# A change to a kernel

A Trainium2 kernel in raw Bass. Each change is traced through the code before it is run; then its result is given, and at the end why.

## The inputs

From the reference program:

~~~python
kernel_name = 'mk_early_fusion_d1_tok_img1024_r4_a8685e'
~~~

The reference program's inputs, by name, type and shape:

~~~text
x: float32 [8, 256, 64, 2]
txt: float32 [8, 512, 256]
L0_tok_log_dt: float32 [256]
L0_tok_inv_A_real: float32 [256, 64]
L0_tok_A_imag: float32 [256, 64]
L0_tok_B_ri: float32 [256, 64, 2]
L0_attn_Wq: float32 [256, 1024]
L0_attn_Wk: float32 [256, 256]
L0_attn_Wv: float32 [256, 256]
L0_attn_Wo: float32 [1024, 256]
L0_ffn_Wr: float32 [256, 8]
L0_ffn_br: float32 [8]
L0_ffn_W1: float32 [8, 256, 512]
L0_ffn_b1: float32 [8, 512]
L0_ffn_W2: float32 [8, 512, 256]
L0_ffn_b2: float32 [8, 256]
~~~

## The kernel

This version passes the check below. Parts that the changes do not touch are left out, as marked.

~~~python
import math
from contextlib import ExitStack
import numpy as np
import concourse.bass as bass
from concourse import mybir
P = 128
NB, SEQ, D = 8, 768, 256
IMG, TXT = 256, 512
NS = 64
HEADS, KV, DH = 16, 4, 64
GH = HEADS // KV
TT = SEQ // P
IT = IMG // P
KC = D // P
TOK = NB * SEQ
NE, FF, TOPK = 8, 512, 2
FC = FF // P
EPS = 1e-5
LOADED = (5 * KC + 2) * 16
NIT = NB * KV
STRIDE = TOK + P
# ... lines 22 to 27 stand in the diff
I32 = mybir.dt.int32
U32 = mybir.dt.uint32
ALU = mybir.AluOpType
ACT = mybir.ActivationFunctionType
AX = mybir.AxisListType
def hold(eng, sem, value):
    eng.wait_ge(sem, value)
    eng.nop(nofuse=True)
class Tally:
    def __init__(self, eng, sem, base=0):
        self.eng, self.sem, self.base, self.n = eng, sem, base, 0
# ... lines 39 to 42 left out
    def link(self, ins):
        self.eng.wait_ge(self.sem, self.base + self.mark(ins))
def token_rows(img_d, c):
    return img_d[c].rearrange("r d -> (r d)").rearrange("(q x b) -> x q b", x=16, b=64)
def normalise_rows(v, k, x, ln, tiles):
    st, mv, ve, y, y2 = ln
    some = slice(tiles[0], tiles[-1] + 1)
    for t in tiles:
        k.mark(v.bn_stats(st[:, t, :], x[:, t, :]))
    v.wait_ge(k.sem, k.base + k.n)
    for t in tiles:
        k.mark(v.bn_aggr(mv[:, t, :], st[:, t, :]))
    v.wait_ge(k.sem, k.base + k.n)
    k.link(v.tensor_scalar(ve[:, some], mv[:, some, 1], EPS, None, ALU.add))
# ... lines 57 to 63 left out
    for t in tiles:
        last = v.tensor_scalar(x[:, t, :], x[:, t, :], mv[:, t, 0:1], y[:, t:t + 1], ALU.subtract, ALU.mult)
    return last
def vandermonde(nc, sem, io, ident, img_d, wq, wk, wv, wr, br, loaded, x0, ln, x_in, text_ready):
    AN, BN = 4, 64
    GM = NB * AN
    HH = IMG // P
# ... lines 71 to 74 left out
    with ExitStack() as ctx:
        def sb(name, shape, dt=F32):
            return ctx.enter_context(nc.sbuf_tensor(name, shape, dt))
        wre, wim = sb("wre", [P, P, BN + 1]), sb("wim", [P, P, BN + 1])
        kt = sb("kt", [P, HH * 32, BN])
# ... lines 80 to 94 left out
        sq = kt[:].rearrange("p q b -> p (q b)").rearrange("p (r x) -> p r x", r=2)
        def square(r, n):
            return sq[:, r, 0:P * n].rearrange("p (h n) -> p h n", n=n)
        ps = ctx.enter_context(nc.psum_tensor("ps_v", [P, 8, 512], F32))
# ... lines 99 to 105 left out
        with nc.Block() as block:
            @block.sync
            def _(sp):
                sp.dma_start(logdt[:], io["log_dt"].rearrange("(a p) -> p a", p=P), allow_slow_non_contiguous=True).then_inc(loaded_a, 16)
                sp.dma_start(inva[:], io["inv_A_real"].rearrange("(a p) n -> p a n", p=P)).then_inc(loaded_a, 16)
                sp.dma_start(aim[:], io["A_imag"].rearrange("(a p) n -> p a n", p=P)).then_inc(loaded_a, 16)
                sp.dma_start(bri[:], io["B_ri"].rearrange("(a p) n r -> p a n r", p=P)).then_inc(loaded_a, 16)
                for c in range(NB):
                    sp.dma_start(cnat[:, c], io["x"][c].rearrange("(a p) n r -> p a n r", p=P)).then_inc(loaded_c, 16)
                for c in range(KC):
                    rows = slice(P * c, P * c + P)
                    sp.dma_start(wv[:, c], io["Wv"][rows]).then_inc(loaded, 16)
                    for h in range(2):
                        half = slice(DH // 2 * h, DH // 2 * (h + 1))
                        for w, name in ((wk, "Wk"), (wq, "Wq")):
                            sp.dma_start(w[:, c, h].rearrange("p (x d) -> p x d", d=DH // 2),
                                         io[name][rows].rearrange("p (x d) -> p x d", d=DH)[:, :, half]).then_inc(loaded, 16)
                sp.dma_start(wr[:], io["Wr"].rearrange("(k p) n -> p k n", p=P)).then_inc(loaded, 16)
                sp.dma_start(br[:], io["br"].unsqueeze(0).to_broadcast([P, NE])).then_inc(loaded, 16)
                sp.dma_start(x0[:, IT:TT, :], io["txt"][0].rearrange("(t p) d -> p t d", p=P)).then_inc(x_in, 16)
                for q in range(4):
                    sp.wait_ge(bank_out, 2 * (q + 1))
                    for n in (q, q + 4):
                        sp.dma_start(token_rows(img_d, 0)[:, 8 * n:8 * n + 8, :], kt[0:P:NB, 8 * n:8 * n + 8, :]).then_inc(stored, 16)
                sp.wait_ge(stored, 16 * 8)
                sp.wait_ge(loaded, LOADED)
            @block.gpsimd
            def _(pool):
                pool.memset(ident[:], 0.0).then_inc(id_ready, 1)
# ... lines 135 to 138 left out
            def _(act):
# ... lines 140 to 150 left out
                for q in range(4):
                    act.wait_ge(bank_full, q + 1)
                    for n in (q, q + 4):
                        act.activation(kt[:, 8 * n:8 * n + 8, :], ps[:, n].rearrange("p (q b) -> p q b", b=BN), ACT.Copy).then_inc(bank_out, 1)
            @block.tensor
            def _(pe):
                pe.wait_ge(id_ready, 2)
                pe.wait_ge(loaded_c, 16 * NB)
                for q in range(4):
                    for k in range(4):
                        c, r = (4 * q + k) // 2, k % 2
                        last = pe.transpose(ps[:, 1 + q, P * k:P * k + P], cnat[:, c].rearrange("p a n r -> p (a n) r")[:, :, r], ident[:])
                    last.then_inc(tr_c, 1)
                pe.wait_ge(nat_ready, 1)
                b2v = b2[:].rearrange("p a n r -> p (a n) r")
                for k, src in enumerate((zre[:], zim[:], b2v[:, :, 0], b2v[:, :, 1])):
                    last = pe.transpose(ps[:, 0, P * k:P * k + P], src, ident[:])
                last.then_inc(tr_z, 1)
                pe.wait_ge(ct_ready, 4)
                for q in range(4):
                    pe.wait_ge(g_ready, q + 1)
                    for k in range(8):
                        for j in range(4):
                            h = 4 * (8 * q + k) + j
                            for n, (g, w) in enumerate(((gre, wre), (gim, wim))):
                                for half in range(2):
                                    lo = NS * half
                                    last = pe.matmul(ps[GM * j:GM * j + GM, 4 * half + q, BN * k:BN * k + BN],
                                                     g[lo:lo + NS, h].rearrange("p a c -> p (a c)"),
                                                     w[lo:lo + NS, h, 0:BN], start=(n == 0), stop=(n == 1))
                    last.then_inc(bank_full, 1)
            @block.vector
            def _(v):
# ... lines 184 to 189 left out
                link(v.tensor_scalar(kf, tk, MAGIC, None, ALU.subtract))
# ... lines 191 to 223 left out
                def cmul(ore, oim, ar, ai, br, bi):
                    n = ore.shape[2]
                    t1, t2, t3, t4 = (tm[k][:, 0:P * n].rearrange("p (h n) -> p h n", n=n) for k in range(4))
                    mark(v.tensor_tensor(t1, ar, br, ALU.mult))
                    mark(v.tensor_tensor(t2, ai, bi, ALU.mult))
                    mark(v.tensor_tensor(t3, ar, bi, ALU.mult))
                    link(v.tensor_tensor(t4, ai, br, ALU.mult))
                    mark(v.tensor_tensor(ore, t1, t2, ALU.subtract))
# ... lines 232 to 238 left out
                for stage, k in enumerate(SQUARE):
# ... lines 240 to 245 left out
                    link(v.tensor_tensor(wre[:, :, even], square(0, k // 2), square(1, k // 2), ALU.subtract))
# ... lines 247 to 253 left out
                for q in range(4):
# ... lines 255 to 258 left out
                    br, bi = (b[:, heads].unsqueeze(3).to_broadcast(shape) for b in (bare, baim))
                    mark(v.tensor_tensor(t1, br, cr, ALU.mult))
                    mark(v.tensor_tensor(t2, bi, ci, ALU.mult))
                    mark(v.tensor_tensor(t3, br, ci, ALU.mult))
                    link(v.tensor_tensor(t4, bi, cr, ALU.mult))
                    mark(v.tensor_tensor(gre[:, heads], t1, t2, ALU.add))
                    v.tensor_tensor(gim[:, heads], t4, t3, ALU.subtract).then_inc(g_ready, 1)
                    v.wait_ge(g_ready, q + 1)
                v.wait_ge(x_in, 16)
                normalise_rows(v, Tally(v, text_dve), x0, ln, range(IT, TT)).then_inc(text_ready, 1)
    return kt
def load_rows(eng, oT, oT_d, oT_in, b, q):
    oT_b = oT_d.rearrange("(b g) p h s -> b p g h s", g=KV)[b]
    for half in range(2):
# ... lines 273 to 279 stand in the diff
    NQ, NJ = P // QD, SEQ // QD
    HALFSTEPS = STEPS // 2
    RING = 4
    HH = DH // 2
    TURN = [(0, 0), (0, 1), (1, 0), (1, 1)]
    Q_JOBS = [("q", c, h) for c, h in TURN]
    K_JOBS = [("k", c, h) for c, h in TURN]
# ... lines 287 to 300 left out
    LINKS = 6
    NORMS = 2 * TT + 15
    Q_MOVES, K_MOVES, V_MOVES, V_STORES = 4, 4, NQ, NQ
    with ExitStack() as ctx:
        def sb(name, shape, dt=F32):
            return ctx.enter_context(nc.sbuf_tensor(name, shape, dt))
        table = sb("a_table", [P, 2, SEQ])
        st, mv, ve, y, y2 = ln
        xT = sb("a_xT", [P, KC, SEQ])
# ... lines 310 to 319 stand in the diff
        prob = sb("a_prob", [P, RING, SEQ])
        o = sb("a_o", [P, 2, TT, NQ, QD])
        inv_d = nc.dram_tensor("inv_d", (QD, NQ, QD), F32, kind="Internal").ap()
        q_d = nc.dram_tensor("q_d", (P, 2, SEQ), F32, kind="Internal").ap()
        v_d = nc.dram_tensor("v_d", (2, KV, QD, NQ, TT, DH), F32, kind="Internal").ap()
        S = ctx.enter_context(nc.psum_tensor("ps_s", [P, 2, 2, 512], F32))
        O = ctx.enter_context(nc.psum_tensor("ps_o", [P, NQ, 512], F32))
        table_in, norm_dve, norm_ready = sem("a_table_in"), sem("a_norm_dve"), sem("a_norm_ready")
# ... lines 328 to 387 left out
        def rotate(eng, job, c, number, scratch, made, free):
            done, base = part[job], number * LINKS
# ... lines 390 to 396 left out
            eng.wait_ge(done, base + 4)
            for f in free:
                eng.wait_ge(*f)
            eng.tensor_tensor(out[:, 0, tok], scratch[0], scratch[1], ALU.subtract).then_inc(done, 1)
            eng.tensor_tensor(out[:, 1, tok], scratch[2], scratch[3], ALU.add).then_inc(done, 1)
            eng.wait_ge(done, base + LINKS)
        def stats(eng, n, at):
            k = Tally(eng, norm_dve, n * NORMS)
# ... lines 405 to 411 left out
            if at == 0:
                eng.wait_ge(x_in, n * 32 + 32)
# ... lines 414 to 418 left out
            elif at == 2:
                eng.wait_ge(norm_dve, k.base + k.n)
                for t in range(TT):
                    k.mark(eng.bn_aggr(mv[:, t, :], st[:, t, :]))
                eng.wait_ge(norm_dve, k.base + k.n)
# ... lines 424 to 426 left out
            elif at == 3:
                eng.wait_ge(norm_dve, k.base + k.n)
# ... lines 429 to 431 left out
        with nc.Block() as block:
            @block.sync
            def _(sp):
                def load(b):
                    sp.dma_start(x[:, 0:IT, :], img_d[b].rearrange("(t p) d -> p t d", p=P)).then_inc(x_in, 16)
                    sp.dma_start(x[:, IT:TT, :], io["txt"][b].rearrange("(t p) d -> p t d", p=P)).then_inc(x_in, 16)
                def move_k(par, g):
                    for r in range(2):
                        for h in range(2):
                            at = DH * r + HH * h
# ... lines 442 to 447 left out
                def load_q(par, i):
                    hold(sp, q_stored, i * 16)
                    for r in range(2):
                        for h in range(2):
                            at = DH * r + HH * h
                            sp.dma_start(qT[at:at + HH, par], q_d[:, h, :].rearrange("(j p) s -> p j s", p=HH)).then_inc(q_in[par], 16)
                def store_v(b):
                    hold(sp, x_out, v_made(b))
                    pause(sp, v_in, (b - 1) * (KV * V_MOVES * 16))
                    for n in range(NQ):
                        sp.dma_start(v_d[b % 2, :, :, n].rearrange("g r t d -> r g t d"), vraw[QD * n:QD * n + QD]).then_inc(v_stored, 16)
                def move_v(b, g):
                    pause(sp, pv_done, (b * KV + g) * NJ)
                    hold(sp, v_stored, b * (V_STORES * 16) + V_STORES * 16)
                    for q in range(NQ):
                        sp.dma_start(vrep[QD * q:QD * q + QD], v_d[b % 2, g]).then_inc(v_in, 16)
                def move_inv(i):
                    hold(sp, inv_ready, i + 1)
                    for q in range(NQ):
                        sp.dma_start(inv_d[:, q, :], invT[QD * q:QD * q + QD, :]).then_inc(inv_stored, 16)
                    hold(sp, inv_stored, i * (16 * NQ) + 16 * NQ)
                    pause(sp, o_done, i)
                    for c in range(2):
                        sp.dma_start(invrow[DH * c:DH * c + DH].rearrange("p h t q s -> p (h t q s)"),
                                     inv_d[HALFSTEPS * c:HALFSTEPS * c + HALFSTEPS].rearrange("n q s -> (n q s)").unsqueeze(0).to_broadcast([DH, HALFSTEPS * P])).then_inc(inv_in, 16)
                def store(i):
                    hold(sp, o_done, i + 1)
                    sp.dma_start(oT_d[i], o[:].rearrange("p h t q s -> p h (t q s)")).then_inc(o_stored, 16)
                def iteration(b, g):
                    i = b * KV + g
                    if first_it(i):
                        hold(sp, x_done, IMAGE_AT + 1)
                        hold(sp, rows_stored, (NB - 1) * 16)
                        load(1)
                    if g == KV - 2 and b + 2 < NB:
                        hold(sp, x_done, job_no(b, 1, len(JOBS[1])))
                        load(b + 2)
# ... lines 485 to 502 left out
                    if not first_it(i):
                        store(i - 1)
                def next_stage():
                    hold(sp, x_out, job_no(NB, 0, 0))
                    hold(sp, part["q"], NIT * (2 * LINKS))
                    hold(sp, part["k"], NB * (2 * LINKS))
                    for par in range(2):
                        hold(sp, k_in[par], NB * 2 * (K_MOVES * 16))
                    hold(sp, q_stored, (NIT - 1) * 16)
# ... lines 512 to 517 stand in the diff
                    store(NIT - 1)
                    hold(sp, o_stored, NIT * 16)
                sp.dma_start(x[:, 0:IT, :], img_d[0].rearrange("(t p) d -> p t d", p=P)).then_inc(x_in, 16)
                sp.dma_start(table[:], io["rotary"]).then_inc(table_in, 16)
                for c in range(1, NB):
                    sp.dma_start(token_rows(img_d, c), kt[c:P:NB]).then_inc(rows_stored, 16)
                for r in (1, 0):
                    hold(sp, part["k"], (2 - r) * LINKS)
                    for h in range(2):
                        at = DH * r + HH * h
                        sp.dma_start(kT[at:at + HH, 0, :], kp[0:HH, h, HALF * r:HALF * r + HALF]).then_inc(k_in[0], 16)
                hold(sp, part["q"], 2 * LINKS)
                for j in (0, 2, 1, 3):
                    for r in range(2):
                        for h in range(2):
                            at = DH * r + HH * h
                            sp.dma_start(qT[at:at + HH, 0, j, :], qp[HH * j:HH * j + HH, h, :]).then_inc(q_first[j], 16)
                loop(sp, iteration, drain)
            @block.tensor
            def _(pe):
                def project(X, job, c, h, xn, g):
                    if job == "text":
                        for m in range(TT - IT):
                            last = pe.transpose(X[:, P * m:P * m + P], x[:, IT + m, P * c:P * c + P], ident[:])
                    elif job == "image":
                        for m in range(4):
                            last = pe.transpose(X[:, P * m:P * m + P], x[:, m % IT, P * (m // IT):P * (m // IT) + P], ident[:])
                    elif job == "n":
                        for m in range(4):
                            k, t = (4 * c + m) // TT, (4 * c + m) % TT
                            last = pe.transpose(X[:, P * m:P * m + P], x[:, t, P * k:P * k + P], ident[:])
                    elif job == "v":
                        for t in range(2):
                            tok = slice(P * (2 * c + t), P * (2 * c + t) + P)
                            for k in range(KC):
                                last = pe.matmul(X[:, KV * DH * t:KV * DH * (t + 1)], xn[:, k, tok], wv[:, k, :], start=(k == 0), stop=(k == KC - 1))
                    else:
                        for k in range(KC):
                            w = wq[:, k, h, P * g:P * g + P] if job == "q" else wk[:, k, h, :]
                            last = pe.matmul(X[:, 0:HALF], w, xn[:, k, HALF * c:HALF * c + HALF], start=(k == 0), stop=(k == KC - 1))
                    last.then_inc(x_done, 1)
                def scores(b, g, s):
# ... lines 560 to 567 left out
                    for r in range(2):
                        rows = slice(DH * r, DH * r + DH)
                        last = pe.matmul(S[:, s % 2, r, 0:HALF], qT[rows, par, 2 * hp + c, P * t:P * t + P], kT[rows, par, :], start=True, stop=True)
                    last.then_inc(scores_ready, 1)
                def values(par, j):
                    for c in range(2):
                        for q in range(NQ):
                            rows = slice(QD * q, QD * q + QD)
                            last = pe.matmul(O[DH * c:DH * c + DH, q, 0:HALF], vrep[rows, j % NQ, j // NQ, :], keys(par, c, j, rows),
                                             start=(j == 0), stop=(j == NJ - 1))
                    last.then_inc(pv_done, 1)
# ... lines 579 to 586 left out
                def iteration(b, g):
                    i = b * KV + g
                    for s in range(STEPS):
# ... lines 590 to 592 left out
                        for bb, gg, n, (job, c, h) in jobs_at(b, g, s):
                            if n < NQ and (bb or gg):
                                pe.wait_ge(o_out, (bb * KV + gg) * NQ + (n + 1 - NQ))
                            pe.wait_ge(x_out, job_no(bb, gg, n - NQ + 1))
                            if (job, c) == ("n", 0):
                                pe.wait_ge(norm_ready, bb + 2)
                            project(O[:, n % NQ], job, c, h, xT, (gg + 2) % KV)
                def drain():
                    for n in range(NJ // GROUP):
                        group(NB - 1, KV, n)
                pe.wait_ge(text_ready, 1)
                pe.wait_ge(loaded, LOADED)
                for n, (job, c, h) in enumerate(FIRST):
                    if n == IMAGE_AT:
                        pe.wait_ge(norm_ready, 1)
                    wait(pe, x_out, n if n in (2, IMAGE_AT + 1) else n - NQ + 1)
# ... lines 609 to 614 stand in the diff
                    act.wait_ge(x_done, n + 1)
                    if free:
                        act.wait_ge(*free)
                    if job == "text":
                        out = act.activation(xT[:, c, IT * P:SEQ], X, ACT.Copy)
                    elif job == "image":
                        out = act.activation(xT[:, :, 0:IT * P], X.rearrange("p (k s) -> p k s", k=KC), ACT.Copy)
                    elif job == "n":
                        out = act.activation(xT[:].rearrange("p c s -> p (c s)")[:, 4 * P * c:4 * P * (c + 1)], X, ACT.Copy)
                    elif job == "v":
                        out = act.activation(vraw[:, :, 2 * c:2 * c + 2, :].rearrange("p g t d -> p t g d"), X.rearrange("p (t g d) -> p t g d", t=2, g=KV), ACT.Copy)
                    elif job == "q":
                        out = act.activation(raw[:, c, h, :], X[:, 0:HALF], ACT.Copy, scale=DH ** -0.5)
# ... lines 628 to 630 left out
                def exps(i, par, s):
                    act.wait_ge(max_ready, i * STEPS + s + 1)
                    wait(act, t_ready, i * STEPS + s - RING + 1)
                    act.activation(prob[:, s % RING, :].rearrange("p (r k) -> p r k", r=2), S[:, s % 2, :, 0:HALF], ACT.Exp,
# ... lines 635 to 641 left out
                def copies(b, g, s):
                    for bb, gg, n, (job, c, h) in jobs_at(b, g, s):
# ... lines 644 to 650 left out
                        evacuate(O[:, n % NQ], job_no(bb, gg, n), job, c, h, free)
# ... lines 652 to 665 left out
                def drain():
                    exps(NIT - 1, 1, STEPS - 1)
                    for q in range(NQ):
                        copy_o(NIT - 1, q)
                for n, (job, c, h) in enumerate(FIRST):
                    free = (part["q"], (2 - c) * LINKS) if n >= FIRST_AT["q1"] and h == 0 else None
                    evacuate(O[:, n % NQ], n, job, c, h, free)
                loop(act, iteration, drain)
            @block.gpsimd
            def _(pool):
                scratch = [prod[:, n, :] for n in range(4)]
                def normalise(n):
                    for at in range(3, 6):
                        stats(pool, n, at)
                    hold(pool, norm_dve, n * NORMS + NORMS)
                    for t in range(TT):
                        last = pool.tensor_scalar(x[:, t, :], x[:, t, :], mv[:, t, 0:1], y[:, t:t + 1], ALU.subtract, ALU.mult)
                    last.then_inc(norm_ready, 1)
                def scale_o(i):
                    pool.wait_ge(o_out, i * NQ + NQ)
# ... lines 686 to 703 left out
            @block.vector
            def _(v):
                def maxima(i, s):
                    v.wait_ge(scores_ready, i * STEPS + s + 1)
                    v.tensor_reduce(nmax[:, s % RING:s % RING + 1], S[:, s % 2, :, 0:HALF], AX.XY, ALU.max, negate=True).then_inc(max_ready, 1)
# ... lines 709 to 713 left out
                def invert(i, par):
                    wait(v, inv_stored, i * (16 * NQ))
# ... lines 716 to 736 left out
                v.wait_ge(x_in, 32)
                k = Tally(v, norm_dve)
                normalise_rows(v, k, x, ln, range(IT)).then_inc(norm_ready, 1)
                v.nop().then_inc(norm_dve, NORMS - k.n)
                v.memset(inv[:], 1.0).then_inc(set_ready, 1)
                v.wait_ge(set_ready, 1)
                v.wait_ge(table_in, 16)
                for job, c, number in (("k", 1, 0), ("k", 0, 1), ("q", 1, 0), ("q", 0, 1)):
# ... lines 745 to 751 stand in the diff
    st, mv = sb("r_st", [P, TT, 6]), sb("r_mv", [P, TT, 2])
    ve, sd, y, y2, rstd = (sb(f"r_s{n}", [P, TT]) for n in range(5))
    xn = sb("r_xn", [P, 2, TT, DX])
    xT = sb("r_xT", [P, KC, SEQ])
    lg, m8, i8 = sb("r_lg", [P, TT, NE]), sb("r_m8", [P, TT, 8]), sb("r_i8", [P, TT, 8], U32)
    top = sb("r_top", [P, TT, TOPK])
    hot = sb("r_hot", [P, TOPK, TT, NE])
    mask, off, slot = sb("r_mask", [P, TT, NE]), sb("r_off", [P, TT, NE]), sb("r_slot", [P, TT, NE])
    pick = sb("r_pick", [P, TOPK, TT, NE])
    posf = sb("r_posf", [P, TOPK, TT])
    idx = sb("r_idx", [P, 2, TOPK, TT], U32)
    gr = sb("r_gr", [P, TT])
    tile_no, pairs, pads = sb("r_tile_no", [P, NT]), sb("r_pairs", [P, NT]), sb("r_pads", [P, DX])
    full, needs_dve = sb("r_full", [P, 1]), sem("r_needs_dve")
    tok_i = sb("r_tok_i", [P, NB, TT], I32)
    dl, ex, den = (sb(f"r_g{n}", [P, TT]) for n in range(3))
# ... lines 768 to 775 stand in the diff
    table_dve, zeroed = sem("r_table_dve"), [sem(f"r_zeroed{q}") for q in range(2)]
    h_stored, tail_ready, placed = sem("r_h_stored"), sem("r_tail_ready"), sem("r_placed")
    norm_dve, pick_dve, place_dve = sem("r_norm_dve"), sem("r_pick_dve"), sem("r_place_dve")
    scattered = [sem(f"r_scattered{q}") for q in range(2)]
    TURN_AT, LOGITS_AT, COUNTS_AT = 1, 3, 4
    NORM, PICK, PLACE = 2 * TT + 4, 2 * TT + 4, TT + 7
    def loop(iteration, drain, eng):
        iteration(0, 0)
        with eng.Fori(0, (NB - 2) // 2) as k:
            iteration(k * 2 + 1, 1)
            iteration(k * 2 + 2, 0)
# ... lines 787 to 792 stand in the diff
        assert NE == NB
        for b in range(NB):
            if b + 1 < NB:
                sp.wait_ge(oT_free, b * TT + 3)
                load_rows(sp, oT, oT_d, oT_in, b + 1, (b + 1) % 2)
# ... lines 798 to 803 stand in the diff
            row = sp.value_load(tail_i[0:1, x:x + 1], min_val=x * STRIDE, max_val=x * STRIDE + TOK)
            sp.dma_start(xs_d[bass.ds(row, P), :], pads[:]).then_inc(zeroed[0], 16)
        sp.wait_ge(table_ready, 1)
    @block.gpsimd
    def _(pool):
        pool.memset(ones[:], 1.0).then_inc(const, 1)
        pool.wait_ge(const, 1)
        pool.affine_select(out=below[:], in_=ones[:], compare_op=ALU.is_gt, fill=0.0, base=0,
                           pattern=[[1, P]], channel_multiplier=-1).then_inc(const, 1)
        pool.iota(eight[:], [[1, NE]], base=0, channel_multiplier=0, allow_small_or_imprecise_dtypes=True).then_inc(const, 1)
        pool.iota(base[:], [[STRIDE, NE]], base=0, channel_multiplier=0, allow_small_or_imprecise_dtypes=True).then_inc(const, 1)
        pool.iota(tile_no[:], [[1, NT]], base=0, channel_multiplier=0, allow_small_or_imprecise_dtypes=True).then_inc(const, 1)
        pool.memset(pads[:], 0.0).then_inc(const, 1)
        pool.memset(xn[:, :, :, D + 5:DX], 0.0).then_inc(const, 1)
        pool.iota(tok_i[:], [[SEQ, NB], [P, TT]], base=0, channel_multiplier=1).then_inc(const, 1)
        pool.wait_ge(const, 6)
        pool.memset(pads[:, D + 1:D + 1 + TOPK], -2.0).then_inc(const, 1)
        pool.iota(pads[:, D:D + 1].bitcast(I32), [[0, 1]], base=TOK, channel_multiplier=1).then_inc(const, 1)
        pool.iota(pairs[:, 1:NT], [[16, NT // 2], [0, 2]], base=0, channel_multiplier=0, allow_small_or_imprecise_dtypes=True).then_inc(const, 1)
        pool.nop().then_inc(xn_free, 2)
        def scatter(b, k, q):
            hold(pool, idx_ready, b + 2)
            for t in range(TT):
                if not (isinstance(b, int) and b == NB - 1):
                    paced = (b + 1) * TT + COUNTS_AT + 3 + t
                    hold(pool, h1_ready, min(paced, NB * TT + 3) if isinstance(b, int) else paced)
                for e in range(TOPK):
                    pool.indirect_dma_start(out=xs_d, out_offset=bass.IndirectOffsetOnAxis(ap=idx[:, q, e, t:t + 1], axis=0),
                                            in_=xn[:, q, t, :], in_offset=None).then_inc(scattered[q], 16)
            pool.wait_ge(scattered[q], k * (TT * TOPK * 16) + TT * TOPK * 16)
            if isinstance(b, int) and b >= NB - 2:
# ... lines 835 to 837 left out
                pool.nop().then_inc(placed, 1)
# ... lines 839 to 845 left out
    @block.tensor
    def _(pe):
        def project(b, q, t, beside=None):
            pe.wait_ge(oT_in[2 * q + t // 3], (b >> 1) * (KV * 16) + KV * 16)
            pe.wait_ge(h1_ready, b * TT + t + 1)
            for c in range(KV * 2):
                last = pe.matmul(A[:, t % 3, 0:D], oT[:, q, c // 2, c % 2, P * t:P * t + P], wo[:, c, :], start=(c == 0), stop=(c == KV * 2 - 1))
                if beside is not None and c >= KV * 2 - TT:
                    logits(beside, [c - (KV * 2 - TT)])
            last.then_inc(oT_free, 1)
        def turn(b, q):
            pe.wait_ge(xn_ready, b + 1)
            for n in range(3):
                for m in range(4):
                    c, t = (4 * n + m) // TT, (4 * n + m) % TT
                    last = pe.transpose(XT[:, n, P * m:P * m + P], xn[:, q, t, P * c:P * c + P], ident[:])
                last.then_inc(tr_done, 1)
        def logits(b, tiles):
# ... lines 864 to 866 left out
            for t in tiles:
                for c in range(KC):
                    last = pe.matmul(L[:, NE * t:NE * t + NE], xT[:, c, P * t:P * t + P], wr[:, c, :], start=(c == 0), stop=(c == KC - 1))
            if TT - 1 in tiles:
                last.then_inc(lg_done, 1)
        def counts(b):
            pe.wait_ge(const, 2)
            pe.wait_ge(mask_ready, b + 2)
            pe.wait_ge(idx_ready, b + 1)
            m = mask[:].rearrange("p t e -> p (t e)")
# ... lines 877 to 883 stand in the diff
                if not first(b) and t == COUNTS_AT:
                    counts(b - 1)
        def drain():
            turn(NB - 1, 1)
            logits(NB - 1, range(TT))
            counts(NB - 1)
        pe.wait_ge(wo_in, 16)
        loop(iteration, drain, pe)
    @block.scalar
    def _(act):
        def root(b):
            act.wait_ge(var_ready, b + 1)
            act.activation(sd[:], ve[:], ACT.Sqrt).then_inc(sd_ready, 1)
        def turned(b):
            for n in range(3):
                act.wait_ge(tr_done, b * 3 + n + 1)
                act.activation(xT[:].rearrange("p c s -> p (c s)")[:, 512 * n:512 * n + 512], XT[:, n], ACT.Copy).then_inc(xT_ready, 1)
# ... lines 901 to 912 stand in the diff
                if not isinstance(b, int):
# ... lines 914 to 921 stand in the diff
            exp_gap(NB - 1)
            act.wait_ge(tail_ready, 1)
            for x in range(1, NE, 2):
                row = act.value_load(tail_i[0:1, x:x + 1], min_val=x * STRIDE, max_val=x * STRIDE + TOK)
                act.dma_start(xs_d[bass.ds(row, P), :], pads[:]).then_inc(zeroed[1], 16)
        loop(iteration, drain, act)
    @block.vector
    def _(v):
        def add(b, q, t):
            if t == 0:
# ... lines 932 to 941 stand in the diff
            hold(v, norm_dve, k.base + k.n)
            for t in range(TT):
                k.mark(v.bn_aggr(mv[:, t, :], st[:, t, :]))
            v.wait_ge(norm_dve, k.base + k.n)
            v.tensor_scalar(ve[:], mv[:, :, 1], EPS, None, ALU.add).then_inc(var_ready, 1)
            v.wait_ge(sd_ready, b + 1)
            k.link(v.reciprocal(y[:], sd[:]))
            k.link(v.tensor_tensor(y2[:], y[:], y[:], ALU.mult))
            k.link(v.tensor_tensor(y2[:], y2[:], ve[:], ALU.mult))
            k.link(v.tensor_scalar(y2[:], y2[:], -0.5, 1.5, ALU.mult, ALU.add))
            assert k.n == NORM
            v.tensor_tensor(rstd[:], y[:], y2[:], ALU.mult).then_inc(rstd_ready, 1)
# ... lines 954 to 960 stand in the diff
            v.wait_ge(lg_done, b + 1)
            k.mark(v.tensor_tensor(lg[:], L[:, 0:TT * NE].rearrange("p (t e) -> p t e", e=NE), br[:].unsqueeze(1).to_broadcast([P, TT, NE]), ALU.add))
            hold(v, pick_dve, k.base + k.n)
            for t in range(TT):
                k.mark(v.max(m8[:, t, :], lg[:, t, :]))
            hold(v, pick_dve, k.base + k.n)
            for t in range(TT):
                k.mark(v.max_index(i8[:, t, :], m8[:, t, :], lg[:, t, :]))
            v.wait_ge(pick_dve, k.base + k.n)
# ... lines 970 to 973 left out
            v.wait_ge(pick_dve, k.base + k.n)
            assert k.n == PICK
            v.tensor_tensor(mask[:], hot[:, 0], hot[:, 1], ALU.add).then_inc(mask_ready, 1)
            v.tensor_tensor(dl[:], m8[:, :, 1], m8[:, :, 0], ALU.subtract).then_inc(gap_ready, 1)
        def place(b, q):
# ... lines 979 to 982 left out
            v.tensor_copy(xn[:, q, :, D].bitcast(I32), tok_i[:, b, :])
            v.tensor_copy(xn[:, q, :, D + 1:D + 1 + TOPK], top[:])
            v.tensor_copy(xn[:, q, :, D + 3], gr[:])
            v.tensor_tensor(xn[:, q, :, D + 4], ex[:], gr[:], ALU.mult)
            v.wait_ge(count_done, b + 1)
            k.link(v.tensor_copy(off[:, 0, :], run[:]))
            for t in range(TT):
                out = off[:, t + 1, :] if t < TT - 1 else run[:]
# ... lines 991 to 994 left out
            v.wait_ge(place_dve, k.base + k.n)
            k.mark(v.tensor_reduce(posf[:], pick[:], AX.X, ALU.add))
            v.wait_ge(place_dve, k.base + k.n)
            assert k.n == PLACE, k.n
            v.tensor_copy(idx[:, q], posf[:]).then_inc(idx_ready, 1)
        def iteration(b, q):
            for t in range(TT + 1):
                add(b, q, t)
                if not first(b) and t == LOGITS_AT:
                    choose(b - 1)
                if not first(b) and t == COUNTS_AT:
                    place(b - 1, 1 - q)
            norm(b, q)
        def drain():
            choose(NB - 1)
            place(NB - 1, 1)
            v.tensor_copy(tail_i[:], run[:]).then_inc(tail_ready, 1)
            k = Tally(v, needs_dve)
            k.link(v.tensor_scalar(full[:], off[:, 0, 0:1], 1.0 / P, -1.0, ALU.mult, ALU.add))
            k.link(v.tensor_scalar(needs_i[:], tile_no[:, 0:AHEAD], full[:], 1.0, ALU.is_gt, ALU.add))
            tile_table(v, sb, table_dve, run, base, tile_no, pairs, exp_i, src_i, held_by, adds_i, table_ready).then_inc(adds_ready, 1)
        v.nop().then_inc(h1_ready, 3)
# ... lines 1017 to 1019 left out
        v.tensor_copy(run[:], base[:]).then_inc(run_ready, 1)
        v.wait_ge(run_ready, 1)
        loop(iteration, drain, v)
    return placed, h_stored
def tile_table(v, sb, dve, run, base, j, pairs, exp_i, src_i, held_by, adds_i, rows_ready):
# ... lines 1025 to 1030 left out
    link(v.tensor_tensor(n[:], run[:], base[:], ALU.subtract))
# ... lines 1032 to 1042 left out
    link(v.tensor_tensor(start[:], j[:], start[:], ALU.subtract))
# ... lines 1044 to 1047 left out
    v.tensor_scalar(src_i[:], start[:], run[:, NE - 1:NE], None, ALU.min).then_inc(rows_ready, 1)
    link(v.tensor_tensor(turn[:, 1:NT], e[:, 1:NT], e[:, 0:NT - 1], ALU.is_gt))
    return v.scalar_tensor_tensor(out=adds_i[:, 1:NT], in0=turn[:, 1:NT], scalar=16.0, in1=pairs[:, 1:NT], op0=ALU.mult, op1=ALU.add)
def experts(nc, block, sb, PS, sem, io, ident, xs_d, acc_d, exp_i, src_i, needs_i, held_by, adds_i, weights, placed, h_stored, table_ready, adds_ready):
    RING = 4
# ... lines 1053 to 1058 left out
    X, H, Y = PS[:, 0:2], PS[:, 2:4], PS[:, 4:6]
    x_in, w1_in = ([sem(f"e_{n}_in{q}") for q in range(RING)] for n in ("x", "w1"))
# ... lines 1061 to 1081 left out
    def _(sp):
        def load(j, n):
            if isinstance(j, int) and j < AHEAD:
                needs = sp.value_load(at(needs_i, j), min_val=1, max_val=2)
                hold(sp, placed, needs)
            row = sp.value_load(at(src_i, j), min_val=0, max_val=SLOTS - P)
            sp.dma_start(x[:, n, :], xs_d[bass.ds(row, P), :]).then_inc(x_in[n], 16)
        def load_w1(j, n):
            ex = sp.value_load(at(exp_i, j), min_val=0, max_val=NE - 1)
            sp.dma_start(w1[:, n], io["W1"][bass.ds(ex, 1)].rearrange("o (c p) f -> p (o c) f", p=P)).then_inc(w1_in[n], 16)
# ... lines 1092 to 1094 left out
        def tile(j, n):
# ... lines 1096 to 1101 left out
            if isinstance(j, int) and j == AHEAD - RING - 1:
                sp.wait_ge(placed, 2)
# ... lines 1104 to 1107 left out
    def _(pe):
        def turn_x(j, n):
            q = n % 2
            pe.wait_ge(x_in[n], (j >> 2) * 16 + 16)
            wait(pe, xT_ready, j - 1)
            for c in range(KC):
                last = pe.transpose(X[:, q, P * c:P * c + P], x[:, n, P * c:P * c + P], ident[:])
            last.then_inc(xt_done, 1)
        def up(j, n):
# ... lines 1117 to 1120 left out
            for f in range(FC):
                for c in range(KC):
                    last = pe.matmul(H[:, q, P * f:P * f + P], w1[:, n, c, P * f:P * f + P], xT[:, q, P * c:P * c + P], start=(c == 0), stop=(c == KC - 1))
            last.then_inc(h_done, 1)
        def down(j, q, ex):
            pe.wait_ge(hT_ready, j + 1)
            wait(pe, y_ready, j - 1)
            for c in range(FC):
                last = pe.matmul(Y[:, q, 0:D], hT[:, q, P * c:P * c + P], w2[:, bass.ds(ex, 1), c, :], start=(c == 0), stop=(c == FC - 1))
            last.then_inc(y_done, 1)
# ... lines 1131 to 1142 left out
    @block.scalar
    def _(act):
        def copy_x(j, q):
            act.wait_ge(xt_done, j + 1)
            wait(act, h_done, j - 1)
            act.activation(xT[:, q, :], X[:, q, 0:D], ACT.Copy).then_inc(xT_ready, 1)
        def relu_h(j, n):
# ... lines 1150 to 1153 left out
            for f in range(FC):
                last = act.activation(hT[:, q, P * f:P * f + P], H[:, q, P * f:P * f + P], ACT.Relu, bias=b1_now[:, n, f:f + 1], scale=1.0)
            last.then_inc(hT_ready, 1)
# ... lines 1157 to 1163 left out
    @block.gpsimd
    def _(pool):
        def tile(j, n):
            q = n % 2
            if not (isinstance(j, int) and j < 3):
                others = pool.value_load(at(adds_i, j), min_val=16, max_val=(NT // 2 + 1) * 16)
# ... lines 1170 to 1176 left out
            pool.indirect_dma_start(out=acc_d, out_offset=bass.IndirectOffsetOnAxis(ap=row_i[:, n:n + 1], axis=0),
                                    in_=y[:, n, :], in_offset=None, compute_op=ALU.add, bounds_check=TOK - 1, oob_is_err=False).then_inc(added[q], 16)
        pool.wait_ge(adds_ready, 1)
        pool.wait_ge(h_stored, 16 * NB)
        loop(pool, tile)
    @block.vector
    def _(v):
        def bias_h(j, n):
            ex = v.value_load(at(exp_i, j), min_val=0, max_val=NE - 1)
            wait(v, hT_ready, j - RING + 1)
            v.tensor_copy(b1_now[:, n, :], b1[:, bass.ds(ex, 1), :].rearrange("p o f -> p (o f)")).then_inc(b1_ready, 1)
        def bias_y(j, n):
            q = n % 2
            ex = v.value_load(at(exp_i, j), min_val=0, max_val=NE - 1)
            v.wait_ge(y_done, j + 1)
            v.tensor_tensor(y[:, n, :], Y[:, q, 0:D], b2[:, bass.ds(ex, 1), :].rearrange("p o f -> p (o f)"), ALU.add).then_inc(bias_ready, 1)
            hold(v, bias_ready, j + 1)
            v.tensor_scalar(y[:, n, :], y[:, n, :], gate[:, n:n + 1], None, ALU.mult).then_inc(y_ready, 1)
        def gates(j, n):
            hold(v, x_in[n], (j >> 2) * 16 + 16)
            if not (isinstance(j, int) and j < RING):
                hold(v, added[n % 2], ((j - RING) >> 1) * 16 + 16)
            v.tensor_copy(row_i[:, n:n + 1], x[:, n, D:D + 1].bitcast(U32))
            v.tensor_tensor(is_it[:, n, :], x[:, n, D + 1:D + 1 + TOPK], held_by[:, bass.ds(j, 1)].to_broadcast([P, TOPK]), ALU.is_equal).then_inc(gate_dve, 1)
            hold(v, gate_dve, j * 2 + 1)
            v.tensor_tensor(share[:, n, :], is_it[:, n, :], x[:, n, D + 3:D + 3 + TOPK], ALU.mult).then_inc(gate_dve, 1)
# ... lines 1203 to 1209 left out
        hold(v, table_ready, 1)
        loop(v, tile)
        bias_y(NT - 1, (NT - 1) % RING)
def program(nc, x, txt, log_dt, inv_A_real, A_imag, B_ri, Wq, Wk, Wv, Wo, Wr, br, W1, b1, W2, b2, rotary, out):
    io = dict(x=x, txt=txt, log_dt=log_dt, inv_A_real=inv_A_real, A_imag=A_imag, B_ri=B_ri, Wo=Wo, Wr=Wr, br=br,
              W1=W1, b1=b1, W2=W2, b2=b2, rotary=rotary, Wq=Wq, Wk=Wk, Wv=Wv)
    img_d = nc.dram_tensor("img_d", (NB, IMG, D), F32, kind="Internal").ap()
    oT_d = nc.dram_tensor("oT_d", (NIT, P, 2, SEQ), F32, kind="Internal").ap()
    acc_d = out.rearrange("b s d -> (b s) d")
    xs_d = nc.dram_tensor("xs_d", (SLOTS, DX), F32, kind="Internal").ap()
    with ExitStack() as ctx:
        def sb(name, shape, dt=F32):
            return ctx.enter_context(nc.sbuf_tensor(name, shape, dt))
        def sem(name):
            return ctx.enter_context(nc.semaphore(name))
        ident = sb("ident", [P, P])
        wr, br = sb("wr", [P, KC, NE]), sb("br", [P, NE])
# ... lines 1227 to 1232 stand in the diff
                return held.enter_context(nc.sbuf_tensor(name, shape, F32))
            wq, wk, wv = early("wq", [P, KC, 2, HEADS * DH // 2]), early("wk", [P, KC, 2, KV * DH // 2]), early("wv", [P, KC, KV * DH])
            loaded = sem("loaded")
            x0 = early("a_x", [P, TT, D])
# ... lines 1237 to 1255 stand in the diff
    inv_freq = (f(1.0) / f(10000.0) ** (np.arange(0, DH, 2, dtype=f) / f(DH))).astype(f)
    angle = inv_freq[:, None] * np.arange(SEQ, dtype=f)[None, :]
    return np.ascontiguousarray(np.tile(np.stack([np.cos(angle), np.sin(angle)], 1), (P // (DH // 2), 1, 1)).astype(f))
_INS = ["x", "txt", "L0_tok_log_dt", "L0_tok_inv_A_real", "L0_tok_A_imag", "L0_tok_B_ri",
        "L0_attn_Wq", "L0_attn_Wk", "L0_attn_Wv", "L0_attn_Wo",
        "L0_ffn_Wr", "L0_ffn_br", "L0_ffn_W1", "L0_ffn_b1", "L0_ffn_W2", "L0_ffn_b2"]
def kernel(**inputs):
# ... lines 1263 to 1272 left out
    args.append(nc.dram_tensor("out_0_dram", (NB, SEQ, D), F32, kind="ExternalOutput").ap())
# ... lines 1274 to 1276 left out
~~~

## The check

Each version is built for the chip and then run in the instruction-level simulator with its race detector on. The run must end, and the outputs must be finite and agree with the reference within bounds. A version can fail by a data race, a semaphore race, a deadlock, NaN or inf, wrong values, a read of memory that it has not written, or a refusal by the build. The simulator fills memory that was never written with NaN and refuses most reads of bytes that still belong to an earlier tile.

## Change 1, to the kernel above

~~~diff
--- before.py
+++ after.py
@@ -22,6 +22,7 @@
 SLOTS = NE * STRIDE
 NT = TOK * TOPK // P + NE - 1
 AHEAD = 8
+AHEAD_T = 3
 DX = D + 8
 F32 = mybir.dt.float32
 F32R = mybir.dt.float32r
@@ -273,7 +274,7 @@
         tok = slice(SEQ // 2 * half, SEQ // 2 * (half + 1))
         for g in range(KV):
             eng.dma_start(oT[:, q, g, :, tok], oT_b[:, g, :, tok]).then_inc(oT_in[2 * q + half], 16)
-def attention(nc, sem, io, ident, img_d, oT_d, wq, wk, wv, loaded, kt, wo, oT, wo_in, oT_in, x, ln, x_in, text_ready):
+def attention(nc, sem, io, ident, img_d, oT_d, wq, wk, wv, loaded, kt, wo, oT, wo_in, oT_in, oT_free, h0, h_in, PS, x, ln, x_in, text_ready):
     STEPS = GH * TT
     HALF = SEQ // 2
     QD = 32
@@ -310,10 +311,11 @@
         raw = sb("a_raw", [P, 4, 2, HALF])
         prod = sb("a_prod", [P, 4, HALF])
         qp, kp = sb("a_qp", [P, 2, SEQ]), sb("a_kp", [P, 2, SEQ])
+        vraw = sb("a_vraw", [P, KV, TT, DH])
         probT = sb("a_probT", [P, NJ, STEPS, QD])
         qT = sb("a_qT", [P, 2, GH, SEQ])
         kT = sb("a_kT", [P, 2, HALF])
-        vraw, vrep = sb("a_vraw", [P, KV, TT, DH]), sb("a_vrep", [P, NQ, TT, DH])
+        vrep = sb("a_vrep", [P, NQ, TT, DH])
         nmax, rsum = sb("a_nmax", [P, RING]), sb("a_rsum", [P, 2, STEPS])
         inv, invT = sb("a_inv", [P, QD]), sb("a_invT", [P, QD])
         invrow = sb("a_invrow", [P, 2, TT, NQ, QD])
@@ -512,6 +514,8 @@
                     hold(sp, q_in[1], q_loads(NIT - 1))
                     sp.dma_start(wo[:], io["Wo"].rearrange("(k p) n -> p k n", p=P)).then_inc(wo_in, 16)
                     load_rows(sp, oT, oT_d, oT_in, 0, 0)
+                    sp.dma_start(h0[:, 0:IT, :], img_d[0].rearrange("(t p) d -> p t d", p=P)).then_inc(h_in[0], 16)
+                    sp.dma_start(h0[:, IT:TT, :], io["txt"][0].rearrange("(t p) d -> p t d", p=P)).then_inc(h_in[0], 16)
                 def drain():
                     next_stage()
                     move_inv(NIT - 1)
@@ -609,6 +613,12 @@
                     project(O[:, n % NQ], job, c, h, xT, 0 if n < FIRST_AT["q1"] else 1)
                 pe.wait_ge(x_out, FIRST_AT["q1"])
                 loop(pe, iteration, drain)
+                pe.wait_ge(wo_in, 16)
+                pe.wait_ge(oT_in[0], KV * 16)
+                for t in range(AHEAD_T):
+                    for c in range(KV * 2):
+                        last = pe.matmul(PS[:, t, 0:D], oT[:, 0, c // 2, c % 2, P * t:P * t + P], wo[:, c, :], start=(c == 0), stop=(c == KV * 2 - 1))
+                    last.then_inc(oT_free, 1)
             @block.scalar
             def _(act):
                 def evacuate(X, n, job, c, h, free):
@@ -745,7 +755,7 @@
                     rotate(v, job, c, number, [prod[:, n, :] for n in range(4)], FIRST.index((job, c, 1)) + 1, [])
                 v.wait_ge(rows_stored, (NB - 1) * 16)
                 loop(v, iteration, drain)
-def route(nc, block, sb, PS, sem, io, ident, img_d, oT_d, xs_d, acc_d, oT, oT_in, wo_in, h1, run, base, exp_i, src_i, tail_i, needs_i, held_by, adds_i, wo, wr, br, weights, weights_in, table_ready, adds_ready):
+def route(nc, block, sb, PS, sem, io, ident, img_d, oT_d, xs_d, acc_d, oT, oT_in, oT_free, wo_in, h0, h_in, h1, run, base, exp_i, src_i, tail_i, needs_i, held_by, adds_i, wo, wr, br, weights, weights_in, table_ready, adds_ready):
     w2, b1, b2 = weights
     below, ones = sb("r_below", [P, P]), sb("r_ones", [P, P])
     eight = sb("r_eight", [P, NE])
@@ -768,8 +778,7 @@
     A, XT, L = PS[:, 0:3], PS[:, 3:6], PS[:, 6]
     C = PS[:, 7, 0:2 * TT * NE].rearrange("p (r t e) -> p r t e", r=2, t=TT)
     const = sem("r_const")
-    h_in = [sem(f"r_h_in{q}") for q in range(2)]
-    oT_free, h1_ready, var_ready, sd_ready, xn_ready = (sem(f"r_{n}") for n in ("oT_free", "h1_ready", "var_ready", "sd_ready", "xn_ready"))
+    h1_ready, var_ready, sd_ready, xn_ready = (sem(f"r_{n}") for n in ("h1_ready", "var_ready", "sd_ready", "xn_ready"))
     rstd_ready, run_ready, xn_free = sem("r_rstd_ready"), sem("r_run_ready"), sem("r_xn_free")
     tr_done, xT_ready, lg_done = sem("r_tr_done"), sem("r_xT_ready"), sem("r_lg_done")
     mask_ready, count_done, gap_ready, ex_ready, idx_ready = (sem(f"r_{n}") for n in ("mask_ready", "count_done", "gap_ready", "ex_ready", "idx_ready"))
@@ -787,6 +796,8 @@
         iteration(NB - 1, 1)
         drain()
     first = lambda b: isinstance(b, int) and b == 0
+    def resid(b):
+        return h0[:] if first(b) else h1[:, b - 1]
     @block.sync
     def _(sp):
         sp.nop().then_inc(oT_free, 3)
@@ -798,6 +809,8 @@
             sp.dma_start(b1[:, b], io["b1"][b].rearrange("(c p) -> p c", p=P), allow_slow_non_contiguous=True).then_inc(weights_in, 16)
             sp.dma_start(w2[:, b], io["W2"][b].rearrange("(c p) f -> p c f", p=P)).then_inc(weights_in, 16)
             sp.dma_start(b2[:, b], io["b2"][b].unsqueeze(0).to_broadcast([P, D])).then_inc(weights_in, 16)
+            sp.wait_ge(h1_ready, b * TT + (TT + 3))
+            sp.dma_start(acc_d[bass.ds(b * SEQ, SEQ), :].rearrange("(t p) d -> p t d", p=P), resid(b)).then_inc(h_stored, 16)
         sp.wait_ge(weights_in, 3 * NE * 16)
         sp.wait_ge(tail_ready, 1)
         for x in range(0, NE, 2):
@@ -877,7 +890,7 @@
             pe.matmul(C[:, 0].rearrange("p t e -> p (t e)"), below[:], m, start=True, stop=True)
             pe.matmul(C[:, 1].rearrange("p t e -> p (t e)"), ones[:], m, start=True, stop=True).then_inc(count_done, 1)
         def iteration(b, q):
-            for t in range(TT):
+            for t in range(AHEAD_T if first(b) else 0, TT):
                 project(b, q, t, b - 1 if not first(b) and t == LOGITS_AT else None)
                 if not first(b) and t == TURN_AT:
                     turn(b - 1, 1 - q)
@@ -901,12 +914,9 @@
         def exp_gap(b):
             act.wait_ge(gap_ready, b + 1)
             act.activation(ex[:], dl[:], ACT.Exp).then_inc(ex_ready, 1)
-        def store(b):
-            act.wait_ge(h1_ready, b * TT + (TT + 3))
-            act.dma_start(acc_d[bass.ds(b * SEQ, SEQ), :].rearrange("(t p) d -> p t d", p=P), h1[:, b]).then_inc(h_stored, 16)
         def load(b, q):
-            act.dma_start(h1[:, b, 0:IT, :], img_d[b].rearrange("(t p) d -> p t d", p=P)).then_inc(h_in[q], 16)
-            act.dma_start(h1[:, b, IT:TT, :], io["txt"][b].rearrange("(t p) d -> p t d", p=P)).then_inc(h_in[q], 16)
+            act.dma_start(resid(b)[:, 0:IT, :], img_d[b].rearrange("(t p) d -> p t d", p=P)).then_inc(h_in[q], 16)
+            act.dma_start(resid(b)[:, IT:TT, :], io["txt"][b].rearrange("(t p) d -> p t d", p=P)).then_inc(h_in[q], 16)
         def iteration(b, q):
             if not first(b):
                 turned(b - 1)
@@ -914,8 +924,6 @@
                     load(b + 1, 1 - q)
                 exp_gap(b - 1)
             root(b)
-            store(b)
-        load(0, 0)
         load(1, 1)
         def drain():
             turned(NB - 1)
@@ -932,10 +940,10 @@
                 v.wait_ge(h_in[q], (b >> 1) * 32 + 32)
             if t < TT:
                 v.wait_ge(oT_free, b * TT + t + 4)
-                v.tensor_tensor(h1[:, b, t, :], A[:, t % 3, 0:D], h1[:, b, t, :], ALU.add).then_inc(h1_ready, 1)
+                v.tensor_tensor(resid(b)[:, t, :], A[:, t % 3, 0:D], resid(b)[:, t, :], ALU.add).then_inc(h1_ready, 1)
             if t > 0:
                 hold(v, h1_ready, b * TT + t + 3)
-                v.bn_stats(st[:, t - 1, :], h1[:, b, t - 1, :]).then_inc(norm_dve, 1)
+                v.bn_stats(st[:, t - 1, :], resid(b)[:, t - 1, :]).then_inc(norm_dve, 1)
         def norm(b, q):
             k = Tally(v, norm_dve, b * NORM)
             k.n = TT
@@ -954,7 +962,7 @@
             v.wait_ge(rstd_ready, b + 1)
             v.wait_ge(xn_free, b + 1)
             for t in range(TT):
-                last = v.tensor_scalar(xn[:, q, t, 0:D], h1[:, b, t, :], mv[:, t, 0:1], rstd[:, t:t + 1], ALU.subtract, ALU.mult)
+                last = v.tensor_scalar(xn[:, q, t, 0:D], resid(b)[:, t, :], mv[:, t, 0:1], rstd[:, t:t + 1], ALU.subtract, ALU.mult)
             last.then_inc(xn_ready, 1)
         def choose(b):
             k = Tally(v, pick_dve, b * PICK)
@@ -1227,6 +1235,9 @@
         with ExitStack() as ahead:
             wo = ahead.enter_context(nc.sbuf_tensor("wo", [P, KV * 2, D], F32))
             oT = ahead.enter_context(nc.sbuf_tensor("r_oT", [P, 2, KV, 2, SEQ], F32))
+            h0 = ahead.enter_context(nc.sbuf_tensor("r_h0", [P, TT, D], F32))
+            PS = ahead.enter_context(nc.psum_tensor("ps_r", [P, 8, 512], F32))
+        oT_free, h_in = sem("r_oT_free"), [sem(f"r_h_in{q}") for q in range(2)]
         wo_in, oT_in = sem("r_wo_in"), [sem(f"r_oT_in{q}") for q in range(4)]
         with ExitStack() as held:
             def early(name, shape):
@@ -1237,19 +1248,18 @@
             ln = early("a_st", [P, TT, 6]), early("a_mv", [P, TT, 2]), early("a_ve", [P, TT]), early("a_y", [P, TT]), early("a_y2", [P, TT])
             x_in, text_ready = sem("a_x_in"), sem("a_text_ready")
             kt = vandermonde(nc, sem, io, ident, img_d, wq, wk, wv, wr, br, loaded, x0, ln, x_in, text_ready)
-            attention(nc, sem, io, ident, img_d, oT_d, wq, wk, wv, loaded, kt, wo, oT, wo_in, oT_in, x0, ln, x_in, text_ready)
-        room = sb("room", [P, KV * 2 * D + 2 * KV * 2 * SEQ])
-        h1 = sb("h1", [P, NB, TT, D])
+            attention(nc, sem, io, ident, img_d, oT_d, wq, wk, wv, loaded, kt, wo, oT, wo_in, oT_in, oT_free, h0, h_in, PS, x0, ln, x_in, text_ready)
+        room = sb("room", [P, KV * 2 * D + 2 * KV * 2 * SEQ + TT * D])
+        h1 = sb("h1", [P, NB - 1, TT, D])
         run, base = sb("run", [P, NE]), sb("base", [P, NE])
         exp_i, src_i = sb("exp_i", [P, NT], I32), sb("src_i", [P, NT], I32)
         tail_i, held_by = sb("tail_i", [P, NE], I32), sb("held_by", [P, NT])
         needs_i = sb("needs_i", [P, AHEAD], I32)
         adds_i, adds_ready = sb("adds_i", [P, NT], I32), sem("adds_ready")
         weights = (sb("ew2", [P, NE, FC, D]), sb("eb1", [P, NE, FC]), sb("eb2", [P, NE, D]))
-        PS = ctx.enter_context(nc.psum_tensor("ps_r", [P, 8, 512], F32))
         table_ready = sem("r_table_ready")
         with nc.Block() as block:
-            placed, h_stored = route(nc, block, sb, PS, sem, io, ident, img_d, oT_d, xs_d, acc_d, oT, oT_in, wo_in, h1, run, base, exp_i, src_i, tail_i, needs_i, held_by, adds_i, wo, wr, br, weights, sem("weights_in"), table_ready, adds_ready)
+            placed, h_stored = route(nc, block, sb, PS, sem, io, ident, img_d, oT_d, xs_d, acc_d, oT, oT_in, oT_free, wo_in, h0, h_in, h1, run, base, exp_i, src_i, tail_i, needs_i, held_by, adds_i, wo, wr, br, weights, sem("weights_in"), table_ready, adds_ready)
             experts(nc, block, sb, PS, sem, io, ident, xs_d, acc_d, exp_i, src_i, needs_i, held_by, adds_i, weights, placed, h_stored, table_ready, adds_ready)
 def rotary_tables():
     f = np.float32
~~~

### Trace

1. The hunks in order.
   - `AHEAD_T = 3` is new. `attention` gains `oT_free, h0, h_in, PS`.
   - `vraw` moves in front of `probT`; `vrep` stays after `kT`.
   - `next_stage` adds two DMAs into `h0`, on `h_in[0]`.
   - PE in attention appends three projections into PS banks 0..2, with `oT_free` increments.
   - `route` takes `h0, h_in, oT_free` as arguments and adds `resid(b)`.
   - The store of h moves from the act queue to sp. PE starts batch 0 at t=3. Act loses `store` and `load(0, 0)`.
   - Vector uses `resid(b)`.
   - `h0` and `PS` are allocated in `ahead`; `room` grows by `TT * D`, and `h1` shrinks to NB-1.

2. SBUF layout, bytes per partition after `ident`, `wr`, `br`. `wo` is 8192, `oT` 49152 and `h0` 6144, so `h0` is 57344..63488. `room` is (2048 + 12288 + 1536)·4 = 63488, an exact cover. `h1` loses 6144, so the second stage's total is unchanged. The attention stack is only reordered.

3. What does `h0` overlay during attention? Offsets, up to small padding:
   - `wq`, `wk`, `wv` end at 12288, x at 18432, and `ln` near 18696.
   - `table` ends at 24840, `xT` at 30984, `raw` at 43272, `prod` at 49416, and `qp`, `kp` at 61704.
   - `vraw` ends at 67848.

   Hence `h0` covers the end of `kp` and the start of `vraw`. Without the reorder it would cover the start of `probT`, which is live in the drain.

4. Is `kp` finished? Before the load, sp holds `part["k"]` at `NB * 2 * LINKS`, so every rotation is written. It also holds `k_in[par]` at 8·2·64 = 1024. Sixteen moves per parity with four DMAs of 16 each give 1024, so every DMA that reads `kp` has landed.

5. Is `vraw` finished? Its writers are act's "v" jobs, and `hold(sp, x_out, job_no(NB, 0, 0))` covers all of them. Its readers are `store_v`'s DMAs on `v_stored`. `move_v(7, g)` holds `v_stored` at 7·64+64 = 512 on the same sp stream. The call sites are in left-out lines. Since `drain` contains only `next_stage`, `move_inv`, `store` and a last hold on `o_stored`, they precede it. The overlay is ordered.

6. Does the new `vraw` place collide with `kt`, whose rows are still being stored early in attention? `wre` and `wim` take 66560 after 18696, so `kt` is about 85256..101640. `vraw` ends at 67848, and its old bytes belonged to `wre`, dead at the earlier block's end. `kt` still lies within `probT`, 67848..141576, as it did within 61704..135432. Vector's `rows_stored` wait before its loop still guards that. `qT` starts above `kt`.

7. PSUM. `PS` is freed with `ahead`, then `ps_v` takes and frees all eight banks, then `S` takes banks 0..3 and `O` banks 4..7. The early matmuls write banks 0, 1 and 2, which are `S`. Can the last `maxima` or `exps(NIT - 1, 1, STEPS - 1)` still be reading there? PE's preceding drain runs `group(NB - 1, KV, n)`. Each `values` call multiplies half of all 24 steps' probabilities, so the group needs every step transposed. A transposed final step follows its Exp, and the Exp waits `max_ready`. Both reads of `S` therefore precede the operands of that drain. The wait inside `group` is left out, but the data dependence must already be guarded. `copy_o(NIT - 1, q)` reads banks 4..7, so it does not meet banks 0..2 even if concurrent. The Trainium skill's PSUM page makes simultaneous access by bank and quadrant the hazard, and these banks differ.

8. Operands of the early matmuls. `wo_in` 16 covers the one `wo` DMA. `oT_in[0]` at 64 covers four `half == 0` loads of tokens 0..383, exactly t = 0, 1, 2. The output is 256 fp32 in one bank, start at c=0 and stop at c=7, as in `project`. The second half is awaited by `project(0, 0, 3)` through `oT_in[1]`.

9. Could this deadlock? PE waits for DMAs issued by sp in `next_stage`. The printed holds there concern projection, rotation and q/k loads, all produced before PE's tail; nothing printed in the drain waits for the three new groups. Then `store` needs the final PV results, already issued. No cycle appears.

10. `oT_free` by hand. Attention leaves 3, and `sp.nop().then_inc(oT_free, 3)` makes 6. Vector waits 4, 5, 6 for t=0..2, then 7 for t=3. `project(0, 0, 3)` waits `h1_ready` 4, meaning the base 3 plus the first add, and then overwrites bank 0. It increments to 7, and batch 0 ends at 9 as before. Does sp's wait for 3 at b=0 pass too early? It frees only `oT[:, 1]`, untouched by PE until later. At b=1 it waits 9, all of batch 0. Could the early increments and the nop mix? They lie in different blocks, with the block end between them. Even arithmetically, t+4 needs t+1 projections beyond the nop's 3.

11. `h_in[0]`: the sp DMAs give 32, and vector's b=0 wait is 32. The next increments come from act's `load(2, 0)`, issued after `turned(0)`, which depends on batch 0's normalised rows and so on the wait having passed. `img_d[0]` was written in the first block, where sp waited `stored` 128; `txt` is an input.

12. `resid(b)`: b=0 gives `h0`, b=1 gives `h1[:, 0]`, b=7 gives `h1[:, 6]`, the last of seven. In the Fori, k=0..2 gives b = 2k+1 and 2k+2; the load of b+1 reaches index 6 at k=2. Add, `bn_stats`, normalisation, load and store all use the same helper, so no old `h1[:, b]` use remains in the printed code. Operands stay fp32 SBUF views.

13. The moved store. Sp waits `h1_ready` at `b * 6 + 9`: 9, 27 for b=3, 51 for b=7, equal to 3 + 6(b+1). `load_rows(b + 1)` is issued before that wait, so batch b+1's input never depends on its own completion. `h_stored` still reaches 128 before pool's accumulation. Removing the act wait also removes an ordering before `turned(b)`; that step still waits `tr_done`, and `root` waits `var_ready`. Act's loads touch distinct `h1` slots, so no overwrite relied on the removed wait.

14. Forecast. The riskiest new access is the write of PS banks 0..2 while attention is ending; the all-steps dependence of the preceding `values` closes it. Next is `h0` over `kp` and `vraw`, closed by the `k_in` hold and the `v_stored` hold in `move_v`. Remaining doubt lies in the left-out lines and in semaphore accounting across the block boundary. A pass is the likelier result.

Verdict before the run: it passes the check (chance of passing: 82 in 100).

### Result

The version passed the check. It also gave the right result on a Trainium2 chip.

## Why change 1 passed

A near version read memory that it had not written, or went out of bounds:

~~~text
RuntimeError: Attempt to read data for psum tensor ps_r (id: 4) accessed memory that's potentially conflicting with
  - ps_s (line 327, 
~~~

From that version to this one:

~~~diff
--- before.py
+++ after.py
@@ -275,5 +275,5 @@
         for g in range(KV):
             eng.dma_start(oT[:, q, g, :, tok], oT_b[:, g, :, tok]).then_inc(oT_in[2 * q + half], 16)
-def attention(nc, sem, io, ident, img_d, oT_d, wq, wk, wv, loaded, kt, wo, oT, wo_in, oT_in, oT_free, h0, h_in, x, ln, x_in, text_ready):
+def attention(nc, sem, io, ident, img_d, oT_d, wq, wk, wv, loaded, kt, wo, oT, wo_in, oT_in, oT_free, h0, h_in, PS, x, ln, x_in, text_ready):
     STEPS = GH * TT
     HALF = SEQ // 2
@@ -618,5 +618,5 @@
                 for t in range(AHEAD_T):
                     for c in range(KV * 2):
-                        last = pe.matmul(S[:, t // 2, t % 2, 0:D], oT[:, 0, c // 2, c % 2, P * t:P * t + P], wo[:, c, :], start=(c == 0), stop=(c == KV * 2 - 1))
+                        last = pe.matmul(PS[:, t, 0:D], oT[:, 0, c // 2, c % 2, P * t:P * t + P], wo[:, c, :], start=(c == 0), stop=(c == KV * 2 - 1))
                     last.then_inc(oT_free, 1)
             @block.scalar
@@ -1237,4 +1237,5 @@
             oT = ahead.enter_context(nc.sbuf_tensor("r_oT", [P, 2, KV, 2, SEQ], F32))
             h0 = ahead.enter_context(nc.sbuf_tensor("r_h0", [P, TT, D], F32))
+            PS = ahead.enter_context(nc.psum_tensor("ps_r", [P, 8, 512], F32))
         oT_free, h_in = sem("r_oT_free"), [sem(f"r_h_in{q}") for q in range(2)]
         wo_in, oT_in = sem("r_wo_in"), [sem(f"r_oT_in{q}") for q in range(4)]
@@ -1248,5 +1249,5 @@
             x_in, text_ready = sem("a_x_in"), sem("a_text_ready")
             kt = vandermonde(nc, sem, io, ident, img_d, wq, wk, wv, wr, br, loaded, x0, ln, x_in, text_ready)
-            attention(nc, sem, io, ident, img_d, oT_d, wq, wk, wv, loaded, kt, wo, oT, wo_in, oT_in, oT_free, h0, h_in, x0, ln, x_in, text_ready)
+            attention(nc, sem, io, ident, img_d, oT_d, wq, wk, wv, loaded, kt, wo, oT, wo_in, oT_in, oT_free, h0, h_in, PS, x0, ln, x_in, text_ready)
         room = sb("room", [P, KV * 2 * D + 2 * KV * 2 * SEQ + TT * D])
         h1 = sb("h1", [P, NB - 1, TT, D])
@@ -1257,5 +1258,4 @@
         adds_i, adds_ready = sb("adds_i", [P, NT], I32), sem("adds_ready")
         weights = (sb("ew2", [P, NE, FC, D]), sb("eb1", [P, NE, FC]), sb("eb2", [P, NE, D]))
-        PS = ctx.enter_context(nc.psum_tensor("ps_r", [P, 8, 512], F32))
         table_ready = sem("r_table_ready")
         with nc.Block() as block:
~~~

The result most easily breaks where the first three projections of `route` are made during attention. PE writes `PS[:, t, 0:D]` for t = 0, 1, 2, and vector later reads the same banks as `A[:, t % 3, 0:D]`, with `A` cut from `PS`. `PS` is now allocated in `ahead`, before `S`, so writer and reader share the tensor `ps_r`.

The near version wrote `S[:, t // 2, t % 2, 0:D]`. With `S` shaped `[P, 2, 2, 512]`, that is bank 2·(t // 2) + t % 2 = t, so likely the same physical banks 0, 1, 2. Its `ps_r` was allocated only after attention. The message says a read for `ps_r` accessed memory "potentially conflicting with" `ps_s`. The reading line is likely vector's add in `route`; the printed part does not name it.

The deciding rule comes from the message and the check's description: the simulator refuses most reads through one tensor of bytes last written through another, even at equal addresses.

Order in time is held separately. The last scores must be exponentiated before they can feed the `values` matmuls that precede the new ones on PE, though the wait in `group` is left out. The `h0` loads come behind the `k_in` holds and, by `v_stored`, behind the reads of `vraw`.

The trace in hindsight. The forecast was right. Step 1, with step 7's bank map, decided it: the write goes to `PS`, in banks 0..2. Neither step says that the checker ties bytes to the tensor that wrote them, which is what the near version's message shows.

Step 6 is false where it says of `vraw` "its old bytes belonged to `wre`". By its own offsets `wre` is 18696..51976 and `wim` 51976..85256, so 61704..67848 lay in `wim`. The conclusion is unaffected, since both are dead.

Step 7 is inexact where it says that each `values` call multiplies half of the 24 steps' probabilities. One matmul has `HALF` = 384 output columns, which is 12 steps of `QD` = 32, and the call runs it for `c` = 0 and 1, so a call takes both halves. That is what makes the group need every step.

Step 5 rests on the left-out calls of `move_v`, and step 7 on the wait inside `group`. The pass settles both for the checker, and the correct chip run shows no harm there in that run.

To carry over. When work for a later stage is moved ahead into an earlier one and its result stays in PSUM, check that it is written through the same tensor that the later stage reads, as well as that the banks match and the earlier readers are done.
